# A change to a kernel

A Trainium2 kernel in raw Bass. Each change is traced through the code before it is run; then its result is given, and at the end why.

## The inputs

From the reference program:

~~~python
kernel_name = 'mk_vit_tower_cls_d1_tok_img768_r4_720362'
~~~

The reference program's inputs, by name, type and shape:

~~~text
x: float32 [16, 3, 96, 96]
cls_tok: float32 [1, 1, 192]
L0_tok_W_emb: float32 [768, 192]
L0_tok_b_emb: float32 [192]
L0_tok_pos_embedding: float32 [1, 37, 192]
L0_tok_cls_token: float32 [1, 1, 192]
L0_attn_qkv_w: float32 [576, 192]
L0_attn_out_w: float32 [192, 192]
L0_attn_anchor_q: float32 [1, 12, 192]
L0_attn_w_local: float32 []
L0_attn_w_stride: float32 []
L0_attn_w_global: float32 []
L0_ffn_Wg: float32 [192, 8]
L0_ffn_W1: float32 [8, 192, 768]
L0_ffn_b1: float32 [8, 768]
L0_ffn_W2: float32 [8, 768, 192]
L0_ffn_b2: float32 [8, 192]
~~~

## The kernel

This version passes the check below. Parts that the changes do not touch are left out, as marked.

~~~python
from contextlib import ExitStack
import numpy as np
import concourse.bass as bass
from concourse import mybir
F32 = mybir.dt.float32
F32R = mybir.dt.float32r
I32 = mybir.dt.int32
U32 = mybir.dt.uint32
ALU = mybir.AluOpType
ACT = mybir.ActivationFunctionType
AX = mybir.AxisListType
IMAGES = 16
CH, SIDE, PATCH = 3, 96, 16
GRID = SIDE // PATCH
D = 192
# ... lines 16 to 18 left out
GTOK = PER * SEQ
GROUPS = -(-IMAGES // PER)
HALF = D // 2
HEADS, HD = 12, 16
HH = HEADS // 2
ANCH = 12
HA = HH * ANCH
WIN, STRIDE = 12, 3
KS = 4
KCH = CH * PATCH * PATCH // 128
E, DF = 8, 768
FCH = DF // 128
TOP = 2
SLOTS = 128
REGION = -(-TOK // SLOTS)
EXTRA = (TOP * TOK - 1) // SLOTS
TILES = E + EXTRA
EMPTY = E * REGION
ROW = D + 2
# ... lines 38 to 45 stand in the diff
ROWS = IMAGES * GRID
# ... lines 47 to 71 left out
def constants():
# ... lines 73 to 97 left out
    put("expert", e)
    put("full", np.broadcast_to(np.arange(1, REGION) * SLOTS, (E, REGION - 1)))
    put("tile", np.broadcast_to(np.arange(EXTRA)[:, None], (EXTRA, E)))
    return c
def build(nc, x, cls_tok, w_emb, b_emb, pos_emb, cls0, qkv_w, out_w, anchor_q, w_loc, w_str, w_glo,
# ... lines 103 to 108 stand in the diff
                return stack.enter_context(nc.sbuf_tensor(name, shape, dt))
            return sb
        def sem(name):
            return ctx.enter_context(nc.semaphore(name))
        ps = [ctx.enter_context(nc.psum_tensor(f"ps{i}", [128, 512], F32)) for i in range(8)]
        sb = pool(ctx)
# ... lines 115 to 120 left out
        ones = sb("ones", [GTOK, 128])
# ... lines 122 to 128 left out
        woT = sb("woT", [HALF, 2, D])
# ... lines 130 to 139 left out
        best = sb("best", [GTOK, GROUPS, TOP])
# ... lines 141 to 147 stand in the diff
        sb = pool(attn)
        wT = sb("wT", [HALF, 2, 3 * D])
        aqT = sb("aqT", [HA, 2, HH, HD])
        aq = sb("aq", [HALF, 2, HA])
        aqs = sb("aqs", [GTOK, D])
# ... lines 153 to 162 left out
        sb = pool(emb)
# ... lines 164 to 172 left out
        sb = pool(attn)
# ... lines 174 to 188 left out
        qas = sb("qas", [HA, 2, 2, GTOK])
        reca = sb("reca", [HA, 2, 2, PER])
        attn.close()
        w2_ahead.close()
# ... lines 193 to 199 stand in the diff
        full = sb("full", [1, E, REGION - 1])
        tiles = sb("tiles", [1, 4, E])
# ... lines 202 to 210 stand in the diff
        def const(name):
            p, n = CONSTS[name]
            return cst[:p, OFF[name]:OFF[name] + n]
        ident = const("ident")
# ... lines 215 to 220 left out
        before = const("before")
# ... lines 222 to 228 left out
        anc_in = sem("anc_in")
# ... lines 230 to 235 stand in the diff
        sums_in = sem("sums_in")
        added = sem("added")
        xs_in = [sem(f"xs_in{i}") for i in range(NS)]
        out_done = sem("out_done")
        pe_patch_turned = sem("pe_patch_turned")
        pe_base = sem("pe_base")
        pe_weights_turned = sem("pe_weights_turned")
# ... lines 243 to 261 left out
        pe_tile_turned = sem("pe_tile_turned")
# ... lines 263 to 297 left out
        dv_w1_low = sem("dv_w1_low")
        dv_x_low = sem("dv_x_low")
# ... lines 300 to 307 left out
        ac_weights = sem("ac_weights")
        ac_anchor_sum = sem("ac_anchor_sum")
# ... lines 310 to 321 left out
        ac_w1_high = sem("ac_w1_high")
        ac_x_high = sem("ac_x_high")
        ac_hidden = sem("ac_hidden")
        ac_hidden_turned = sem("ac_hidden_turned")
        ac_answers = sem("ac_answers")
        gp = sem("gp")
        gp_anchors = sem("gp_anchors")
        gp_ktok_one = sem("gp_ktok_one")
# ... lines 330 to 340 stand in the diff
                "p b (i w) -> p w i b", w=GRID)[:, 3 * wh:3 * wh + 3]
# ... lines 342 to 353 left out
            return ps[7] if g >= 4 else ps[g % 2]
# ... lines 355 to 362 stand in the diff
            engine.wait_ge(pe_embedded, GROUPS)
        def attention_over(engine):
            engine.wait_ge(pe_heads, GROUPS)
        @block.sync
        def _(sp):
# ... lines 368 to 371 left out
            sp.dma_start(wemb[:], w_emb.rearrange("(k p) c -> p k c", p=128)).then_inc(wemb_in, 16)
            sp.dma_start(cst[:, 128:], consts[:, 128:]).then_inc(consts_in, 16)
            sp.wait_ge(dv_posb_zero, 1)
            sp.dma_start(posa[0:1, :], cls_tok.rearrange("a b d -> (a b) d")).then_inc(pos_in, 16)
            sp.dma_start(posa[1:SEQ, :], pos_emb[0]).then_inc(pos_in, 16)
            sp.dma_start(posb[1:2, :], cls0.rearrange("a b d -> (a b) d")).then_inc(pos_in, 16)
            sp.dma_start(posb[2:SEQ, :], b_emb.partition_broadcast(SEQ - 2)).then_inc(pos_in, 16)
            sp.dma_start(qkvw[:], qkv_w.rearrange("(r p) c -> p r c", p=HALF)).then_inc(qkvw_in, 16)
            sp.dma_start(outw[:], out_w.rearrange("(r p) c -> p r c", p=HALF)).then_inc(outw_in, 16)
            sp.dma_start(wgs[:], wg.rearrange("(i p) e -> p i e", p=HALF)).then_inc(wg_in, 16)
# ... lines 382 to 391 stand in the diff
            sp.dma_start(sums[TOK:], blank[:, 0:D]).then_inc(sums_in, 16)
            def load_w2(e):
# ... lines 394 to 416 stand in the diff
                sp.wait_ge(added, 16 * (j - NS + 1))
                load_tile(j)
            sp.wait_ge(added, 16 * TILES)
            flat = out.rearrange("b s d -> (b s) d")
            sp.dma_start(flat.rearrange("(q r) c -> q (r c)", q=IMAGES),
                         sums[0:TOK].rearrange("(q r) c -> q (r c)", q=IMAGES)).then_inc(out_done, 16)
            sp.wait_ge(out_done, 16)
        @block.tensor
        def _(pe):
# ... lines 426 to 429 left out
            def turn_patches(k):
                for wh in range(2):
# ... lines 432 to 442 left out
                    last.then_inc(pe_patch_turned, 1)
# ... lines 444 to 468 left out
            def turn_projections():
                pe.wait_ge(qkvw_in, 16)
                pe.wait_ge(ac_base, 1)
                for i in range(2):
                    for r3 in range(2):
# ... lines 474 to 476 left out
                        last.then_inc(pe_weights_turned, 1)
            def turn_anchors():
                pe.wait_ge(outw_in, 16)
                pe.wait_ge(ac_weights, 3)
                for i in range(2):
                    for r in range(2):
                        last = pe.transpose(ps[4][0:HALF, (2 * i + r) * HALF:(2 * i + r + 1) * HALF],
                                            outw[:, r, i * HALF:(i + 1) * HALF], ident[0:HALF, 0:HALF])
                last.then_inc(pe_weights_turned, 1)
                pe.wait_ge(gp_anchors, 2)
                pe.wait_ge(ac_weights, 4)
                for i in range(2):
                    anchors = aqT[:, i].rearrange("p h d -> p (h d)")
                    pe.transpose(ps[5][0:HALF, i * HA:(i + 1) * HA], anchors, ident[0:HA, 0:HA])
                    last = pe.matmul(ps[5][0:GTOK, 160 + i * HALF:160 + (i + 1) * HALF], ones[0:HA, 0:GTOK], anchors,
                                     start=True, stop=True)
                last.then_inc(pe_weights_turned, 1)
            def embed(g):
                pe.wait_ge(dv_embedded, g - 1)
                for k in range(KCH):
                    embed_part(g, k)
            def xhat_turn(g):
                t0, n, _ = group(g)
                pe.wait_ge(dv_xhat, g + 1)
                if g >= 4:
                    pe.wait_ge(dv_embedded, GROUPS)
                    pe.wait_ge(ac_xhat_turned, g)
                elif g >= 2:
                    pe.wait_ge(ac_xhat_turned, g - 1)
                for i in range(2):
                    last = pe.transpose(xhat_bank(g)[0:HALF, i * GTOK:i * GTOK + n],
                                        xn[0:n, g, i * HALF:(i + 1) * HALF], ident[0:n, 0:n])
# ... lines 509 to 521 stand in the diff
                elif g == 1:
# ... lines 523 to 562 left out
            def key_sums(g):
                t0, n, _ = group(g)
# ... lines 565 to 570 stand in the diff
                t0, n, _ = group(g)
                pe.wait_ge(ac_v, g + 1)
                for i in range(2):
                    last = pe.transpose(ps[3][0:HALF, i * GTOK:i * GTOK + n], ktok[0:n, g % KS, i * HALF:(i + 1) * HALF],
                                        ident[0:n, 0:n])
# ... lines 576 to 656 left out
            def places(g):
# ... lines 658 to 663 left out
                pe.matmul(ps[4][0:n, 0:E], ones[:, 0:n], run[:, g, :], start=False, stop=True).then_inc(pe_places, 1)
# ... lines 665 to 674 left out
            def output_biases(gs):
# ... lines 676 to 681 left out
                for g in gs:
# ... lines 683 to 690 stand in the diff
                    if 0 <= t - 3 < GROUPS:
# ... lines 692 to 723 left out
                if 1 <= t < GROUPS - 3:
                    embed(t + 3)
# ... lines 726 to 744 stand in the diff
                pe.wait_ge(ac_x_high, j + 1)
                pe.wait_ge(dv_x_low, j + 1)
# ... lines 747 to 760 stand in the diff
# ... lines 761 to 768 left out
            def answers(j, expert):
                if j >= 2:
                    pe.wait_ge(ac_answers, j - 1)
                pe.wait_ge(ac_hidden_turned, j + 1)
                pe.wait_ge(dv_hidden_turned, j + 1)
                for k in range(FCH):
                    last = pe.matmul(ps[6 + j % 2][:, 0:D], hidT[:, k, :],
                                     of_expert(w2s[:, :, k, :], expert),
# ... lines 777 to 779 left out
# ... lines 780 to 793 stand in the diff
# ... lines 794 to 808 left out
        def _(ve):
            links = [0]
            def link(ins):
                links[0] += 1
                ins.then_inc(dv, 1)
                ve.wait_ge(dv, links[0])
            ve.memset(ones[:], 1.0).then_inc(dv_one, 1)
# ... lines 816 to 820 left out
            for c in range(CH):
                ve.wait_ge(x_in[c], 16 * GRID)
                ve.tensor_copy(patch_rows(c, 0), image_rows(c, 0)).then_inc(dv_patch_rows, 1)
                for k in (2 * c, 2 * c + 1):
                    ve.wait_ge(pe_patch_turned, 2 * k + 1)
                    ve.tensor_copy(patches_of(0, k), turned(2 * k)).then_inc(dv_patches, 1)
            def blend():
                ve.wait_ge(wv_in, 48)
                link(ve.tensor_reduce(wv[:, 3:4], wv[:, 0:3], AX.X, ALU.max))
                ve.tensor_scalar(wvn[:, 0:3], wv[:, 0:3], wv[:, 3:4], None, ALU.subtract).then_inc(dv_band_diff, 1)
# ... lines 831 to 848 left out
            def embedded(g):
                n = group(g)[1]
                ve.wait_ge(pe_embedded, g + 1)
                ve.tensor_tensor(h[0:n, g, :], ps[6 + g % 2][0:n, 0:D], hbase[0:n, :], ALU.add).then_inc(dv_embedded, 1)
                ve.wait_ge(dv_embedded, g + 1)
                moments(g, n, h[0:n, g, :])
# ... lines 855 to 857 left out
# ... lines 858 to 864 stand in the diff
# ... lines 865 to 877 left out
            def scaled_queries(g):
                t0, n, _ = group(g)
                ve.tensor_tensor(prod[0:n, 2, :], qtok[0:n, g % 2, :], aqs[0:n, :], ALU.mult).then_inc(dv, 1)
                links[0] += 1
                ve.wait_ge(pe_key_sums, g + 1)
                ve.tensor_tensor(prod[0:n, 0:2, :], ps[4][0:n, 0:2 * D].rearrange("p (a c) -> p a c", a=2),
                                 qtok[0:n, g % 2, :].unsqueeze(1).broadcast_to([n, 2, D]), ALU.mult).then_inc(dv_key_sums, 1)
# ... lines 885 to 892 left out
                ve.tensor_tensor(qsc[0:n, g % 2].rearrange("p a (h d) -> p a h d", d=HD),
                                 qtok[0:n, g % 2, :].rearrange("p (h d) -> p h d", d=HD).unsqueeze(1).broadcast_to([n, 3, HEADS, HD]),
                                 den[0:n].unsqueeze(3).broadcast_to([n, 3, HEADS, HD]), ALU.mult).then_inc(dv_queries, 1)
# ... lines 896 to 900 left out
            def over_anchors(g):
# ... lines 902 to 909 left out
                for i in range(2):
                    ve.tensor_tensor(qas[:, g % 2, i, 0:n].rearrange("p (b s) -> p b s", s=SEQ),
                                     ps[0][0:HA, i * GTOK:i * GTOK + n].rearrange("p (b s) -> p b s", s=SEQ),
                                     r[:, i, :].unsqueeze(2).broadcast_to([HA, imgs, SEQ]), ALU.mult).then_inc(dv_anchored, 1)
            def own_blocks(g, m):
# ... lines 915 to 919 left out
                ve.tensor_tensor(kvb[:, g % 2, i, kind * PER:kind * PER + imgs, :],
                                 ps[5][0:HALF, 0:imgs * HALF].rearrange("p (b c) -> p b c", c=HALF),
                                 blk.unsqueeze(1).broadcast_to([HALF, imgs, HALF]), ALU.mult).then_inc(dv_keys_values, 1)
            def windows(g, m):
                t0, n, _ = group(g)
                ve.wait_ge(pe_scores, 4 * g + m + 1)
                ve.tensor_tensor(at[0:n, g % 2, 3 * m:3 * m + 3, 0:n],
                                 ps[6][0:n, 0:3 * n].rearrange("p (a s) -> p a s", a=3),
                                 band[0:n, 0:n].unsqueeze(1).broadcast_to([n, 3, n]), ALU.mult).then_inc(dv_windows, 1)
# ... lines 929 to 945 left out
            def route(g):
# ... lines 947 to 963 left out
                ve.tensor_tensor(diff[0:n, g, 0:1], best[0:n, g, 1:2], best[0:n, g, 0:1], ALU.subtract).then_inc(dv_diff, 1)
                ve.wait_ge(dv_diff, g + 1)
            def send(g):
# ... lines 967 to 976 left out
                ve.tensor_copy(row[0:n, g, :, D + 1].bitcast(U32),
                               const("number")[0:n, g:g + 1].broadcast_to([n, TOP])).then_inc(dv_row, 1)
                ve.wait_ge(dv_row, g + 1)
                link(ve.tensor_scalar(pick[0:n, 0, :], sel[0:n, g, 0, :], row[0:n, g, 0, D:D + 1], None, ALU.mult))
                ve.scalar_tensor_tensor(comb[0:n, g, :], sel[0:n, g, 1, :], row[0:n, g, 1, D:D + 1], pick[0:n, 0, :],
                                        ALU.mult, ALU.add).then_inc(dv_combine, 1)
                ve.wait_ge(dv_combine, g + 1)
# ... lines 984 to 993 stand in the diff
# ... lines 994 to 1026 left out
                if t < GROUPS:
# ... lines 1028 to 1033 stand in the diff
                    embedded(3)
# ... lines 1035 to 1037 left out
            send(GROUPS - 2)
# ... lines 1039 to 1054 stand in the diff
            link(ve.tensor_reduce(count, full[:], AX.X, ALU.add))
            link(ve.tensor_tensor(ge[:, 0, 0:E, :], count.unsqueeze(1).broadcast_to([1, E, E]),
                                  tri[0:1].rearrange("p (a b) -> p a b", a=E), ALU.mult))
# ... lines 1058 to 1068 left out
            def tokens_low(j):
# ... lines 1070 to 1077 stand in the diff
                t0, n, _ = group(g)
# ... lines 1079 to 1081 left out
            for j in range(TILES):
# ... lines 1083 to 1085 left out
                ve.tensor_scalar(hid[:, PASS:DF], ps[3][:, 0:PASS], 0.0, None, ALU.max).then_inc(dv_hidden, 1)
                if j + 2 < TILES:
                    tokens_low(j + 2)
                ve.wait_ge(pe_hidden_turned, 2 * j + 2)
# ... lines 1090 to 1097 stand in the diff
            for c in range(CH):
# ... lines 1099 to 1104 left out
            for c in range(CH):
                ac.wait_ge(x_in[c], 16 * GRID)
                ac.activation(patch_rows(c, 1), image_rows(c, 1), ACT.Copy).then_inc(ac_patch_rows, 1)
                for k in (2 * c, 2 * c + 1):
                    ac.wait_ge(pe_patch_turned, 2 * k + 2)
                    ac.activation(patches_of(1, k), turned(2 * k + 1), ACT.Copy).then_inc(ac_patches, 1)
# ... lines 1111 to 1115 left out
            ac.activation(hbase[:], ps[5][0:GTOK, 0:D], ACT.Copy).then_inc(ac_base, 1)
            ac.wait_ge(dv_eps, 1)
            def root(g, layer):
                t0, n, _ = group(g)
                ac.wait_ge(dv_moments, GROUPS * layer + g + 1)
                ac.activation(rstd[0:n, g:g + 1], mv[0:n, g, 1:2], ACT.Sqrt, bias=epsv[0:n, :]).then_inc(ac_root, 1)
            def xhat_out(g):
                t0, n, _ = group(g)
                ac.wait_ge(pe_xhat_turned, g + 1)
                ac.activation(xhT[:, :, t0:t0 + n],
                              xhat_bank(g)[0:HALF, 0:2 * GTOK].rearrange("p (i t) -> p i t", i=2)[:, :, 0:n],
                              ACT.Copy).then_inc(ac_xhat_turned, 1)
            root(0, 0)
            root(1, 0)
            for m in range(4):
                i, r3 = m // 2, m % 2
# ... lines 1132 to 1144 stand in the diff
                if g >= 2:
                    ac.wait_ge(pe_projected, g - 1)
                ac.activation(oT[:, g % 2, :, 0:n],
                              ps[7][0:HALF, 0:2 * GTOK].rearrange("p (i t) -> p i t", i=2)[:, :, 0:n], ACT.Copy).then_inc(ac_heads, 1)
            def spread(g):
# ... lines 1150 to 1159 left out
                ac.activation(own_columns(g, 0, imgs), by_image(ps[2][0:HALF, 2 * GTOK:4 * GTOK], n, imgs), ACT.Copy).then_inc(ac_strided_queries, 1)
# ... lines 1161 to 1163 left out
                ac.activation(qgT[:, g % 2, :, 0:n],
                              ps[1][0:HALF, 0:2 * GTOK].rearrange("p (i t) -> p i t", i=2)[:, :, 0:n], ACT.Copy).then_inc(ac_global_queries, 1)
# ... lines 1166 to 1169 left out
            def x2_out(g):
# ... lines 1171 to 1174 left out
                ac.activation(x2T[:, g % 2, :, 0:n],
# ... lines 1176 to 1188 stand in the diff
                    ac.wait_ge(pe_keys_turned, t)
                    if t - 1 >= 3:
                        ac.wait_ge(pe_scores, 4 * (t - 3))
                    ac.activation(kT[:, (t - 1) % 3, :, 0:n],
                                  ps[3][0:HALF, 0:2 * GTOK].rearrange("p (i t) -> p i t", i=2)[:, :, 0:n], ACT.Copy).then_inc(ac_keys_turned, 1)
# ... lines 1194 to 1197 left out
                if t == 3:
                    xhat_out(5)
# ... lines 1200 to 1202 left out
                if 0 <= t - 4 < GROUPS:
# ... lines 1204 to 1210 stand in the diff
                    weight(GROUPS - 2)
# ... lines 1212 to 1214 left out
                if 0 <= t - 3 < GROUPS:
# ... lines 1216 to 1220 left out
                    ac.activation(own_columns(g, 1, imgs), by_image(ps[0][0:HALF, 0:2 * GTOK], n, imgs), ACT.Copy).then_inc(ac_from_anchors, 1)
                if 0 <= t - 6 < GROUPS - 3:
                    weight(t - 6)
                if t < GROUPS:
# ... lines 1225 to 1229 left out
                    ac.wait_ge(pe_v, t + 1)
# ... lines 1231 to 1236 stand in the diff
                    root(t - 4, 1)
                if t >= GROUPS + 3:
                    weights_high(t - GROUPS - 2)
            weight(GROUPS - 1)
            weights_high(3)
            weights_high(4)
            combine_out(1)
            def tokens_high(j):
# ... lines 1245 to 1263 stand in the diff
                    ac.wait_ge(pe_hidden_turned, 2 * j - 1)
                ac.activation(hid[:, 0:PASS], ps[2][:, 0:PASS], ACT.Relu).then_inc(ac_hidden, 1)
                if j >= 1:
# ... lines 1267 to 1272 stand in the diff
                ac.activation(hidT[:, 0:3, :].rearrange("p k t -> p (k t)"), ps[4][:, 0:PASS], ACT.Copy).then_inc(ac_hidden_turned, 1)
            weigh(TILES - 1)
        @block.gpsimd
        def _(po):
            linked = {}
            for k, w in enumerate((w_loc, w_str, w_glo)):
                po.dma_start(wv[:, k:k + 1], w.partition_broadcast(GTOK)).then_inc(wv_in, 16)
            for i in range(2):
                po.dma_start(anc[0][:, i, :], anchor_q.rearrange("o a (b d) -> (o a b) d", d=HD)[i * HA:(i + 1) * HA, :]).then_inc(anc_in, 16)
            def link(ins, signal=gp):
                linked[id(signal)] = linked.get(id(signal), 0) + 1
                ins.then_inc(signal, 1)
                po.wait_ge(signal, linked[id(signal)])
            po.wait_ge(dv_anchors, 2)
            po.wait_ge(consts_in, 16)
            for i in range(2):
                link(po.tensor_tensor(aqT[:, i], anc[3][:, i, :].unsqueeze(1).broadcast_to([HA, HH, HD]),
                                      ablk.rearrange("p (a d) -> p a d", d=HD), ALU.mult), gp_anchors)
            link(po.memset(ktok[96:GTOK + 1], 1.0), gp_ktok_one)
            link(po.memset(blank[:, 0:D + 1], 0.0))
            link(po.tensor_copy(blank[:, D + 1:ROW].bitcast(U32), const("number")[:, GROUPS:GROUPS + 1]), gp_blank)
# ... lines 1294 to 1306 stand in the diff
                for k in range(TOP):
# ... lines 1308 to 1314 stand in the diff
                    copy_row(g - 4)
                po.wait_ge(ac_v, g + 1)
                if g >= 2:
                    po.wait_ge(pe_keys_values, 4 * (g - 1))
                for i in range(2):
                    v = vtok[0:n, g % 3, i * HALF:(i + 1) * HALF]
# ... lines 1321 to 1326 stand in the diff
                    po.wait_ge(pe_heads, g - 1)
                for hh in range(HH):
                    link(po.tensor_copy(
                        vexp[0:n, g % 2].rearrange("p (i a) c -> p i a c", i=2)[:, :, hh, hh * HD:(hh + 1) * HD],
# ... lines 1331 to 1349 stand in the diff
        "L0_attn_qkv_w", "L0_attn_out_w", "L0_attn_anchor_q", "L0_attn_w_local", "L0_attn_w_stride",
# ... lines 1351 to 1366 left out
~~~

## The check

Each version is built for the chip and then run in the instruction-level simulator with its race detector on. The run must end, and the outputs must be finite and agree with the reference within bounds. A version can fail by a data race, a semaphore race, a deadlock, NaN or inf, wrong values, a read of memory that it has not written, or a refusal by the build. The simulator fills memory that was never written with NaN and refuses most reads of bytes that still belong to an earlier tile.

## Change 1, to the kernel above

~~~diff
--- before.py
+++ after.py
@@ -38,8 +38,10 @@
 PASS = DF // 2
 AHEAD = 4
 WARM = 10
-GP_SPLITS = (0, 2, 3, 4, 5)
-DV_SPLITS = (1, 6, 7)
+HEAD = 128
+TAIL = D - HEAD
+BIAS_LO = 96
+END = BIAS_LO + 1
 NS = 6
 EPS_LN = 1e-5
 EPS_DEN = 1e-6
@@ -103,6 +105,7 @@
           wg, w1, b1, w2, b2, consts, out):
     sent = nc.dram_tensor("sent", (EMPTY + 1, SLOTS, ROW), F32).ap()
     sums = nc.dram_tensor("sums", (TOK + SLOTS, D), F32).ap()
+    halves = nc.dram_tensor("halves", (2, E, DF), F32).ap()
     with ExitStack() as ctx:
         def pool(stack):
             def sb(name, shape, dt=F32):
@@ -141,7 +144,10 @@
         place = sb("place", [GTOK, TOP])
         index = sb("index", [GTOK, GROUPS, TOP], U32)
         diff = sb("diff", [GTOK, GROUPS, 3])
-        w1s = sb("w1s", [HALF + 1, E, 2, DF])
+        w1s = sb("w1s", [128, E, 2, DF])
+        b1s = sb("b1s", [E, DF])
+        b1hi = sb("b1hi", [E, DF], F32R)
+        b1lo = sb("b1lo", [E, DF], F32R)
         w2_ahead = ctx.enter_context(ExitStack())
         pool(w2_ahead)("w2_ahead", [128, AHEAD, FCH, D])
         attn = ExitStack()
@@ -193,7 +199,7 @@
         moe = ctx.enter_context(ExitStack())
         sb = pool(moe)
         w2s = sb("w2s", [128, E, FCH, D])
-        w1hi = sb("w1hi", [HALF + 1, E, 2, DF], F32R)
+        w1hi = sb("w1hi", [128, E, 2, DF], F32R)
         cT = sb("cT", [E, TOK])
         first = sb("first", [GTOK, GROUPS, D])
         counts = sb("counts", [1, E])
@@ -202,9 +208,10 @@
         ge = sb("ge", [1, 2, EXTRA, E])
         tabf = sb("tabf", [1, 2, EXTRA])
         tab = sb("tab", [1, 2, EXTRA], I32)
-        xs = sb("xs", [SLOTS, NS, ROW])
-        xhi = sb("xhi", [HALF + 1, 2, 2, SLOTS], F32R)
-        xlo = sb("xlo", [HALF + 1, 2, 2, SLOTS], F32R)
+        xs = sb("xs", [SLOTS, NS, ROW + TAIL])
+        xhi = sb("xhi", [128, 2, 2, SLOTS], F32R)
+        xlo = sb("xlo", [128, 2, SLOTS], F32R)
+        xend = sb("xend", [END, 2, SLOTS], F32R)
         hid = sb("hid", [SLOTS, DF])
         hidT = sb("hidT", [128, FCH, SLOTS])
         ys = sb("ys", [SLOTS, 2, D])
@@ -230,6 +237,10 @@
         wv_in = sem("wv_in")
         wg_in = sem("wg_in")
         w1_in = sem("w1_in")
+        b1_in = sem("b1_in")
+        bias_out = sem("bias_out")
+        bias_in = sem("bias_in")
+        dup_in = sem("dup_in")
         w2_in = sem("w2_in")
         sent_blank = sem("sent_blank")
         sent_in = sem("sent_in")
@@ -330,11 +341,11 @@
         gp_blank = sem("gp_blank")
         gp_own = sem("gp_own")
         gp_route_zero = sem("gp_route_zero")
+        gp_bias_split = sem("gp_bias_split")
         gp_vexp_zero = sem("gp_vexp_zero")
         gp_masked_values = sem("gp_masked_values")
         gp_head_values = sem("gp_head_values")
         gp_row = sem("gp_row")
-        gp_w1_low = sem("gp_w1_low")
         block = ctx.enter_context(nc.Block())
         def patches_of(wh, k):
             return xT[:, k, :].rearrange("p (b s) -> p b s", s=SEQ)[:, :, 2:SEQ].rearrange(
@@ -355,8 +366,9 @@
         def by_image(bank, n, imgs):
             return bank.rearrange("p (i t) -> p i t", i=2)[:, :, 0:n].rearrange("p i (b s) -> p i b s", s=SEQ)
         w1lo = w1s[:].bitcast(F32R)
+        def patches_over(engine):
+            engine.wait_ge(pe_patch_turned, 2 * KCH)
         def turning_over(engine):
-            engine.wait_ge(pe_patch_turned, 2 * KCH)
             engine.wait_ge(pe_weights_turned, 6)
             engine.wait_ge(pe_base, 1)
         def embedding_over(engine):
@@ -382,10 +394,11 @@
             sp.dma_start(b2s[:], b2).then_inc(wg_in, 16)
             sp.wait_ge(x_in[CH - 1], 16 * GRID)
             sp.wait_ge(wemb_in, 16)
-            for e in range(E):
-                sp.dma_start(w1s[0:HALF, e], w1[e].rearrange("(i p) f -> p i f", p=HALF)).then_inc(w1_in, 16)
-            for i in range(2):
-                sp.dma_start(w1s[HALF:HALF + 1, :, i, :], b1.unsqueeze(0)).then_inc(w1_in, 16)
+            sp.dma_start(b1s[:], b1).then_inc(b1_in, 16)
+            sp.dma_start(w1s[TAIL:END, :, 1, :], b1.partition_broadcast(END - TAIL)).then_inc(b1_in, 16)
+            for e in range(0, E, 2):
+                sp.dma_start(w1s[:, e:e + 2, 0], w1[e:e + 2, 0:HEAD].rearrange("e p f -> p e f")).then_inc(w1_in, 16)
+                sp.dma_start(w1s[0:TAIL, e:e + 2, 1], w1[e:e + 2, HEAD:D].rearrange("e p f -> p e f")).then_inc(w1_in, 16)
             sp.wait_ge(gp_blank, 1)
             sp.dma_start(sent.rearrange("r p c -> p r c"),
                          blank[:].unsqueeze(1).broadcast_to([SLOTS, EMPTY + 1, ROW])).then_inc(sent_blank, 16)
@@ -394,23 +407,38 @@
                 sp.dma_start(w2s[:, e], w2[e].rearrange("(k p) c -> p k c", p=128)).then_inc(w2_in, 16)
             for e in range(AHEAD):
                 load_w2(e)
+            sp.wait_ge(gp_bias_split, 2)
+            sp.wait_ge(b1_in, 32)
+            sp.dma_start(halves[0], b1hi[:].bitcast(F32)).then_inc(bias_out, 16)
+            sp.dma_start(halves[1], b1lo[:].bitcast(F32)).then_inc(bias_out, 16)
+            sp.wait_ge(bias_out, 32)
+            sp.dma_start(w1s[TAIL:TAIL + 1, :, 1, :], halves[0:1]).then_inc(bias_in, 16)
+            sp.dma_start(w1s[BIAS_LO:END, :, 1, :], halves[1:2]).then_inc(bias_in, 16)
             attention_over(sp)
             for e in range(AHEAD, E):
                 load_w2(e)
+            def repeat_high(e):
+                sp.wait_ge(ac_w1_high, e + 1)
+                sp.dma_start(w1hi[TAIL:128, e, 1, :].bitcast(F32), w1hi[0:TAIL, e, 1, :].bitcast(F32)).then_inc(dup_in, 16)
+            for e in range(E - 2):
+                repeat_high(e)
             sp.wait_ge(sent_in, 16 * TOP * GROUPS)
             def load_tile(j):
                 if j < E:
                     source = sent[j * REGION]
                 else:
                     place_of = sp.value_load(tab[0:1, 1, j - E:j - E + 1], min_val=0, max_val=EMPTY)
-                    source = sent[bass.ds(place_of, 1)].rearrange("r p c -> p (r c)")
-                sp.dma_start(xs[:, j % NS, :], source).then_inc(xs_in[j % NS], 16)
+                    source = sent[bass.ds(place_of, 1)].rearrange("r p c -> (r p) c")
+                sp.dma_start(xs[:, j % NS, 0:D], source[:, 0:D]).then_inc(xs_in[j % NS], 16)
+                sp.dma_start(xs[:, j % NS, D:], source[:, HEAD:]).then_inc(xs_in[j % NS], 16)
             for j in range(NS):
                 load_tile(j)
             for g in range(GROUPS):
                 t0, n, _ = group(g)
                 sp.wait_ge(dv_first, g + 1)
                 sp.dma_start(sums[t0:t0 + n, :], first[0:n, g, :]).then_inc(sums_in, 16)
+            for e in range(E - 2, E):
+                repeat_high(e)
             sp.wait_ge(dv_tab, 1)
             for j in range(NS, TILES):
                 sp.wait_ge(pe_tile_turned, j - NS + 1)
@@ -509,13 +537,10 @@
                 last.then_inc(pe_xhat_turned, 1)
             turn_projections()
             xhat_turn(0)
-            embed(2)
-            turn_anchors()
-            xhat_turn(1)
             def project_qkv(g):
                 t0, n, _ = group(g)
                 if g == 0:
-                    pe.wait_ge(ac_weights, 6)
+                    pe.wait_ge(ac_weights, 4)
                 pe.wait_ge(ac_xhat_turned, g + 1)
                 if g >= 2:
                     pe.wait_ge(ac_strided_queries, g - 1)
@@ -565,6 +590,8 @@
                 pe.wait_ge(dv_features, g + 1)
                 if g >= 1:
                     pe.wait_ge(dv_key_sums, g)
+                else:
+                    pe.wait_ge(ac_weights, 6)
                 pe.matmul(ps[4][0:n, 0:D], band[:, 0:n], ktok[:, g % KS, :], start=True, stop=True)
                 pe.matmul(ps[4][0:n, D:2 * D], strided[0:n, 0:n], ktok[0:n, g % KS, :], start=True, stop=True).then_inc(pe_key_sums, 1)
             def turn_keys(g):
@@ -683,8 +710,9 @@
                     t0, n, _ = group(g)
                     pe.matmul(ps[(6, 7, 4)[g // 2]][0:n, (g % 2) * 256:(g % 2) * 256 + D], cT[:, t0:t0 + n], b2s[:],
                               start=True, stop=True).then_inc(pe_out_bias, 1)
-            pe.wait_ge(wg_in, 32)
             for t in range(GROUPS + 5):
+                if t == 3:
+                    pe.wait_ge(wg_in, 32)
                 if 0 <= t - 3 < GROUPS:
                     through_anchors(t - 3)
                 for m in range(4):
@@ -726,19 +754,22 @@
                 if t < GROUPS:
                     project_qkv(t)
                 if t == 0:
+                    turn_anchors()
+                    xhat_turn(1)
+                    embed(2)
                     embed(3)
             places(GROUPS - 1)
             pe.matmul(ps[0][0:1, 0:E], ones[:, 0:1], run[:, GROUPS, :], start=True, stop=True).then_inc(pe_counts, 1)
             turn_combine(range(4, GROUPS))
             output_biases(range(4, GROUPS))
             def turn_tokens(j):
-                pe.wait_ge(xs_in[j % NS], 16 * (j // NS + 1))
+                pe.wait_ge(xs_in[j % NS], 32 * (j // NS + 1))
                 if j >= 2:
                     pe.wait_ge(dv_x_low, j - 1)
-                for i in range(2):
-                    last = pe.transpose(ps[j % 2][0:HALF, i * SLOTS:(i + 1) * SLOTS],
-                                        xs[:, j % NS, i * HALF:(i + 1) * HALF], ident)
-                last.then_inc(pe_tile_turned, 1)
+                pe.transpose(ps[j % 2][:, 0:SLOTS], xs[:, j % NS, 0:HEAD], ident)
+                pe.transpose(ps[j % 2][:, SLOTS:2 * SLOTS],
+                             xs[:, j % NS, HEAD:D + TAIL],
+                             ident).then_inc(pe_tile_turned, 1)
             def of_expert(weights, expert):
                 return weights[:, bass.ds(expert, 1)].rearrange("p e f -> p (e f)")
             def hidden(j, expert):
@@ -747,14 +778,15 @@
                 for c in range(2):
                     if j >= 1:
                         pe.wait_ge(dv_hidden if c else ac_hidden, j)
-                    first_product = True
-                    for i in range(2):
-                        p = HALF + i
-                        for xx, ww in ((xhi, w1hi), (xlo, w1hi), (xhi, w1lo)):
-                            last = pe.matmul(ps[2 + c][:, 0:PASS], xx[0:p, j % 2, i, :],
-                                             of_expert(ww[0:p, :, i, c * PASS:(c + 1) * PASS], expert),
-                                             start=first_product, stop=(i == 1 and ww is w1lo))
-                            first_product = False
+                    cols = slice(c * PASS, (c + 1) * PASS)
+                    products = ((xhi[:, j % 2, 0, :], w1hi[:, :, 0, cols]),
+                                (xlo[:, j % 2, :], w1hi[:, :, 0, cols]),
+                                (xhi[:, j % 2, 0, :], w1lo[:, :, 0, cols]),
+                                (xhi[:, j % 2, 1, :], w1hi[:, :, 1, cols]),
+                                (xend[:, j % 2, :], w1lo[0:END, :, 1, cols]))
+                    for n, (xx, ww) in enumerate(products):
+                        last = pe.matmul(ps[2 + c][:, 0:PASS], xx, of_expert(ww, expert),
+                                         start=(n == 0), stop=(n == len(products) - 1))
                     last.then_inc(pe_hidden, 1)
             def turn_hidden(j):
                 if j >= 1:
@@ -780,14 +812,13 @@
             turn_tokens(0)
             turn_tokens(1)
             pe.wait_ge(gp_own, 1)
+            pe.wait_ge(bias_in, 32)
             experts = {}
             for j in range(TILES + 1):
                 if j < E:
                     pe.wait_ge(ac_w1_high, j + 1)
-                    if j in GP_SPLITS:
-                        pe.wait_ge(gp_w1_low, GP_SPLITS.index(j) + 1)
-                    else:
-                        pe.wait_ge(dv_w1_low, DV_SPLITS.index(j) + 1)
+                    pe.wait_ge(dv_w1_low, j + 1)
+                    pe.wait_ge(dup_in, 16 * (j + 1))
                     experts[j] = pe.value_load(own[0:1, j:j + 1], min_val=0, max_val=E - 1)
                 elif j < TILES:
                     if j == E:
@@ -858,7 +889,6 @@
             embedded(0)
             embedded(1)
             xhat(0)
-            embedded(2)
             xhat(1)
             def features(g):
                 t0, n, _ = group(g)
@@ -984,10 +1014,12 @@
             ve.wait_ge(gp_route_zero, 2)
             ve.wait_ge(consts_in, 16)
             ve.wait_ge(gp_ktok_one, 1)
-            turning_over(ve)
-            ve.wait_ge(ac_anchor_sum, 1)
+            patches_over(ve)
             for t in range(GROUPS + 5):
+                if t == 1:
+                    ve.wait_ge(ac_anchor_sum, 1)
                 if t == 3:
+                    turning_over(ve)
                     embedding_over(ve)
                 for m in range(4):
                     if 0 <= t - 3 < GROUPS:
@@ -1028,6 +1060,8 @@
                     features(t)
                 if 1 <= t < GROUPS - 3:
                     embedded(t + 3)
+                if t == 0:
+                    embedded(2)
                 if t < 3:
                     xhat(t + 2)
                 if t == 0:
@@ -1039,16 +1073,20 @@
             take_places(GROUPS - 1)
             send(GROUPS - 1)
             attention_over(ve)
-            for s in range(2):
-                link(ve.tensor_copy(xhi[HALF:HALF + 1, s, 1, :], ones[HALF:HALF + 1, :]))
-                link(ve.tensor_scalar(xlo[HALF:HALF + 1, s, 1, :], ones[HALF:HALF + 1, :], 0.0, None, ALU.mult))
+            link(ve.tensor_scalar(xend[TAIL:BIAS_LO], ones[TAIL:BIAS_LO, 0:2].unsqueeze(2).broadcast_to([BIAS_LO - TAIL, 2, SLOTS]),
+                                  0.0, None, ALU.mult))
+            for r in (TAIL, BIAS_LO):
+                link(ve.tensor_copy(xend[r:r + 1], ones[r:r + 1, 0:2].unsqueeze(2).broadcast_to([1, 2, SLOTS])))
             def weights_low(e):
                 ve.wait_ge(ac_w1_high, e + 1)
-                ve.tensor_tensor(w1lo[:, e], w1s[:, e], w1hi[:, e].bitcast(F32), ALU.subtract).then_inc(dv_w1_low, 1)
+                ve.tensor_tensor(w1lo[:, e, 0], w1s[:, e, 0], w1hi[:, e, 0].bitcast(F32), ALU.subtract)
+                ve.tensor_tensor(w1lo[0:TAIL, e, 1], w1s[0:TAIL, e, 1], w1hi[0:TAIL, e, 1].bitcast(F32),
+                                 ALU.subtract).then_inc(dv_w1_low, 1)
             ve.wait_ge(pe_counts, 1)
             ve.tensor_copy(counts[:], ps[0][0:1, 0:E]).then_inc(dv_count, 1)
-            weights_low(DV_SPLITS[0])
             ve.wait_ge(dv_count, 1)
+            weights_low(0)
+            weights_low(1)
             count, start, end, rest = (tiles[:, k, :] for k in range(4))
             link(ve.tensor_tensor(full[:], counts[:].unsqueeze(2).broadcast_to([1, E, REGION - 1]),
                                   const("full").rearrange("p (e r) -> p e r", e=E), ALU.is_gt))
@@ -1070,8 +1108,9 @@
                 ve.wait_ge(ac_x_high, j + 1)
                 if j >= 2:
                     ve.wait_ge(pe_hidden, 2 * (j - 1))
-                ve.tensor_tensor(xlo[0:HALF, j % 2], ps[j % 2][0:HALF, 0:2 * SLOTS].rearrange("p (i t) -> p i t", i=2),
-                                 xhi[0:HALF, j % 2].bitcast(F32), ALU.subtract).then_inc(dv_x_low, 1)
+                ve.tensor_tensor(xlo[:, j % 2, :], ps[j % 2][:, 0:SLOTS], xhi[:, j % 2, 0].bitcast(F32), ALU.subtract)
+                ve.tensor_tensor(xhi[TAIL:128, j % 2, 1, :], ps[j % 2][TAIL:128, SLOTS:2 * SLOTS],
+                                 xhi[TAIL:128, j % 2, 1].bitcast(F32), ALU.subtract).then_inc(dv_x_low, 1)
             tokens_low(0)
             tokens_low(1)
             for g in range(GROUPS):
@@ -1090,8 +1129,8 @@
                 if j >= 1:
                     ve.wait_ge(pe_answers, j)
                 ve.tensor_copy(hidT[:, 3:6, :].rearrange("p k t -> p (k t)"), ps[5][:, 0:PASS]).then_inc(dv_hidden_turned, 1)
-                if j + 1 < len(DV_SPLITS):
-                    weights_low(DV_SPLITS[j + 1])
+                if j + 2 < E:
+                    weights_low(j + 2)
         @block.scalar
         def _(ac):
             ac.dma_start(cst[:, 0:128], consts[:, 0:128]).then_inc(ident_in, 16)
@@ -1132,13 +1171,12 @@
                 ac.wait_ge(pe_weights_turned, m + 1)
                 ac.activation(wT[:, i, 288 * r3:288 * (r3 + 1)], ps[2 + m][0:HALF, 0:288], ACT.Copy).then_inc(ac_weights, 1)
             xhat_out(0)
-            root(2, 0)
-            ac.wait_ge(pe_weights_turned, 5)
-            ac.activation(woT[:].rearrange("p i c -> p (i c)"), ps[4][0:HALF, 0:2 * D], ACT.Copy).then_inc(ac_weights, 1)
-            ac.wait_ge(pe_weights_turned, 6)
-            ac.activation(aqs[:], ps[5][0:GTOK, 160:160 + D], ACT.Copy).then_inc(ac_anchor_sum, 1)
-            ac.activation(aq[:].rearrange("p i c -> p (i c)"), ps[5][0:HALF, 0:2 * HA], ACT.Copy).then_inc(ac_weights, 1)
-            xhat_out(1)
+            def anchors_out():
+                ac.wait_ge(pe_weights_turned, 5)
+                ac.activation(woT[:].rearrange("p i c -> p (i c)"), ps[4][0:HALF, 0:2 * D], ACT.Copy).then_inc(ac_weights, 1)
+                ac.wait_ge(pe_weights_turned, 6)
+                ac.activation(aqs[:], ps[5][0:GTOK, 160:160 + D], ACT.Copy).then_inc(ac_anchor_sum, 1)
+                ac.activation(aq[:].rearrange("p i c -> p (i c)"), ps[5][0:HALF, 0:2 * HA], ACT.Copy).then_inc(ac_weights, 1)
             def heads_out(g):
                 t0, n, _ = group(g)
                 ac.wait_ge(pe_heads, g + 1)
@@ -1176,13 +1214,14 @@
                               ps[1][0:HALF, 0:2 * GTOK].rearrange("p (i t) -> p i t", i=2)[:, :, 0:n],
                               ACT.Copy).then_inc(ac_x2_turned, 1)
             ac.wait_ge(dv_qx_zero, 1)
-            turning_over(ac)
+            patches_over(ac)
             def combine_out(c):
                 lo, hi = 4 * c * GTOK, (4 * GTOK, TOK)[c]
                 ac.wait_ge(pe_combine_turned, c + 1)
                 ac.activation(cT[:, lo:hi], ps[5][0:E, 0:hi - lo], ACT.Copy).then_inc(ac_combine_turned, 1)
             def weights_high(e):
-                ac.activation(w1hi[:, e], w1s[:, e], ACT.Copy).then_inc(ac_w1_high, 1)
+                ac.activation(w1hi[:, e, 0], w1s[:, e, 0], ACT.Copy)
+                ac.activation(w1hi[0:TAIL, e, 1], w1s[0:TAIL, e, 1], ACT.Copy).then_inc(ac_w1_high, 1)
             for t in range(GROUPS + 5):
                 if 0 <= t - 1 < GROUPS:
                     t0, n, _ = group(t - 1)
@@ -1204,7 +1243,7 @@
                     heads_out(t - 4)
                 if t == GROUPS + 3:
                     attention_over(ac)
-                    ac.wait_ge(w1_in, 16 * (E + 2))
+                    ac.wait_ge(w1_in, 16 * E)
                     weights_high(0)
                     root(GROUPS - 1, 1)
                     x2_out(GROUPS - 1)
@@ -1231,6 +1270,11 @@
                     if t >= 3:
                         ac.wait_ge(gp_head_values, HH * (t - 2))
                     ac.activation(vtok[0:n, t % 3, :], ps[3][0:n, 0:D], ACT.Copy).then_inc(ac_v, 1)
+                if t == 0:
+                    anchors_out()
+                    xhat_out(1)
+                    root(2, 0)
+                    turning_over(ac)
                 if t + 3 < GROUPS:
                     root(t + 3, 0)
                 if 0 <= t - 4 < GROUPS - 1:
@@ -1245,19 +1289,17 @@
                 ac.wait_ge(pe_tile_turned, j + 1)
                 if j >= 2:
                     ac.wait_ge(pe_hidden, 2 * (j - 1))
-                ac.activation(xhi[0:HALF, j % 2], ps[j % 2][0:HALF, 0:2 * SLOTS].rearrange("p (i t) -> p i t", i=2),
-                              ACT.Copy).then_inc(ac_x_high, 1)
+                ac.activation(xhi[:, j % 2], ps[j % 2][:, 0:2 * SLOTS].rearrange("p (i t) -> p i t", i=2), ACT.Copy)
+                ac.activation(xend[0:TAIL, j % 2, :], ps[j % 2][0:TAIL, SLOTS:2 * SLOTS], ACT.Copy).then_inc(ac_x_high, 1)
             def weigh(j):
                 ac.wait_ge(pe_answers, j + 1)
                 if j >= 2:
                     ac.wait_ge(added, 16 * (j - 1))
                 ac.activation(ys[:, j % 2, :], ps[6 + j % 2][:, 0:D], ACT.Copy,
-                              scale=xs[:, j % NS, D:D + 1]).then_inc(ac_answers, 1)
+                              scale=xs[:, j % NS, D + TAIL:D + TAIL + 1]).then_inc(ac_answers, 1)
             weights_high(5)
             tokens_high(0)
             tokens_high(1)
-            weights_high(6)
-            weights_high(7)
             for j in range(TILES):
                 ac.wait_ge(pe_hidden, 2 * j + 1)
                 if j >= 1:
@@ -1267,6 +1309,8 @@
                     weigh(j - 1)
                 if j + 2 < TILES:
                     tokens_high(j + 2)
+                if j + 6 < E:
+                    weights_high(j + 6)
                 ac.wait_ge(pe_hidden_turned, 2 * j + 1)
                 if j >= 1:
                     ac.wait_ge(pe_answers, j)
@@ -1294,13 +1338,13 @@
             link(po.tensor_copy(own[:], const("expert")), gp_own)
             link(po.memset(both[:], 0.0), gp_route_zero)
             link(po.memset(run[:, 0, :], 0.0), gp_route_zero)
+            po.wait_ge(b1_in, 32)
+            link(po.tensor_copy(b1hi[:], b1s[:]), gp_bias_split)
+            link(po.tensor_tensor(b1lo[:], b1s[:], b1hi[:].bitcast(F32), ALU.subtract), gp_bias_split)
             def copy_row(g):
                 n = group(g)[1]
                 po.wait_ge(dv_x2, g + 1)
                 link(po.tensor_copy(row[0:n, g, 1, 0:D], row[0:n, g, 0, 0:D]), gp_row)
-            def weights_low(e):
-                po.wait_ge(ac_w1_high, e + 1)
-                link(po.tensor_tensor(w1lo[:, e], w1s[:, e], w1hi[:, e].bitcast(F32), ALU.subtract), gp_w1_low)
             def scatter(g):
                 n = group(g)[1]
                 po.wait_ge(dv_row, g + 1)
@@ -1308,7 +1352,7 @@
                     po.indirect_dma_start(sent.rearrange("r p c -> (r p) c"),
                                           bass.IndirectOffsetOnAxis(ap=index[0:n, g, k:k + 1], axis=0),
                                           row[0:n, g, k, :], None).then_inc(sent_in, 16)
-            turning_over(po)
+            patches_over(po)
             for g in range(GROUPS):
                 t0, n, imgs = group(g)
                 if g >= 4:
@@ -1321,6 +1365,7 @@
                     link(po.tensor_tensor(vm[0:n, g % 2, i], v.unsqueeze(1).broadcast_to([n, 2 * PER, HALF]),
                                           vmask[0:n, :].unsqueeze(2).broadcast_to([n, 2 * PER, HALF]), ALU.mult), gp_masked_values)
                 if g == 0:
+                    turning_over(po)
                     embedding_over(po)
                     link(po.memset(vexp[:], 0.0), gp_vexp_zero)
                 if g >= 2:
@@ -1331,19 +1376,15 @@
                         vtok[0:n, g % 3].rearrange("p (i c) -> p i c", i=2)[:, :, hh * HD:(hh + 1) * HD]), gp_head_values)
             po.wait_ge(sent_blank, 16)
             for g in range(GROUPS - 4, GROUPS + 2):
-                if g == GROUPS - 1:
-                    weights_low(GP_SPLITS[0])
                 if g < GROUPS:
                     copy_row(g)
                 scatter(g - 2)
-            for e in GP_SPLITS[1:]:
-                weights_low(e)
             po.wait_ge(sums_in, 16 * (GROUPS + 1))
             for j in range(TILES):
                 po.wait_ge(ac_answers, j + 1)
                 if j >= 1:
                     po.wait_ge(added, 16 * j)
-                po.indirect_dma_start(sums, bass.IndirectOffsetOnAxis(ap=xs[:, j % NS, D + 1:ROW].bitcast(U32), axis=0),
+                po.indirect_dma_start(sums, bass.IndirectOffsetOnAxis(ap=xs[:, j % NS, D + TAIL + 1:].bitcast(U32), axis=0),
                                       ys[:, j % 2, :], None, compute_op=ALU.add).then_inc(added, 16)
             po.wait_ge(added, 16 * TILES)
 _INS = ["x", "cls_tok", "L0_tok_W_emb", "L0_tok_b_emb", "L0_tok_pos_embedding", "L0_tok_cls_token",
~~~

### Trace

1. The diff, hunk by hunk.
- Constants: HEAD=128, TAIL=64, BIAS_LO=96, END=97. The split tables go.
- DRAM `halves`. SBUF `w1s`/`w1hi` take 128 partitions. New `b1s`, `b1hi`, `b1lo`, `xend`. `xs` widens to ROW+TAIL=258, `xlo` halves.
- Semaphores `b1_in`, `bias_out`, `bias_in`, `dup_in`, `gp_bias_split` come in; `gp_w1_low` goes.
- `turning_over` is split and `patches_over` takes its early places.
- SP: new bias and w1 loads, bias round trip, `repeat_high`, two DMAs per tile.
- PE: `turn_anchors`, `xhat_turn(1)`, `embed(2)` move behind `project_qkv(0)`. The `wg_in` wait moves to t=3. Five products per hidden half.
- VE: `embedded(2)` moves into t=0; `xend` fill; `weights_low` covers every expert.
- ACT: `anchors_out` and `root(2,0)` move into t=0; `weights_high` becomes two instructions; experts 6 and 7 move into the tile loop.
- Pool: bias split added, low halves removed.

2. Shapes of the tile. A source row has 194 columns. `xs[:, j % NS, 0:D]` takes 192, and `D:` has 258-192=66, matching `source[:, HEAD:]` (194-128=66). Columns 192..255 repeat the tail, 256 is the weight, 257 the number. `scale=xs[..., D + TAIL:D + TAIL + 1]` and `ap=xs[:, ..., D + TAIL + 1:]` agree. The second transpose reads 128..255, so 128 columns; both land inside bank `ps[j % 2]`.

3. Arithmetic of the five products. Head: hi·hi, lo·hi, hi·lo. Tail: `xhi` slot 1 has hi in rows 0..63 and, after `tokens_low`, lo in rows 64..127, against w1hi repeated. `xend` has hi in rows 0..63, one in row 64, zero in 65..95, one in 96, against w1 low, bias high, plain bias, bias low. The sum is complete. Rows 65..95 of `w1s` have finite b1 from `partition_broadcast(END - TAIL)`, 33 rows for 64..96. No NaN arises.

4. Bias path. Is any read early? Pool waits `b1_in` 32 (both DMAs) and links its two operations. SP waits `gp_bias_split` 2 and `b1_in` 32, writes `halves`, waits `bias_out` 32, then reloads rows 64 and 96. PE waits `bias_in` 32. Every count is a full total, so this closes.

5. w1 loads: four pairs times two DMAs times 16 = 128 = `16 * E`, a full total. `weights_high` writes rows 0..127 of part 0 and 0..63 of part 1; `weights_low` covers the same rows. Bias rows are disjoint from them.

6. Do buffers turn safely? `tokens_high(j)` and `tokens_low(j)` wait `pe_hidden` 2(j-1), the end of `hidden(j-2)`, which covers `xhi`, `xlo` and `xend`. VE reads the PSUM bank after `ac_x_high` j+1, and `turn_tokens(j)` waits `dv_x_low` j-1. The `xend` constants use starts 64 and 96, linked, and precede `dv_x_low`. Closed.

7. Deadlock in the early reorder? PE at t=0: `project_qkv(0)` needs `ac_weights` 4, which ACT raises before the loop. `turn_anchors` then raises `pe_weights_turned` to 6, `xhat_turn(1)` needs `dv_xhat` 2, raised by VE before its loop. ACT at t=0 copies V, runs `anchors_out`, `xhat_out(1)`, `root(2,0)`; VE's `embedded(2)` needs `embed(2)`, which needs `dv_embedded` 1; `xhat(2)` follows root 2. `embedded(3)` comes next and feeds `root(3,0)`. No cycle in the printed lines. `key_sums(0)` waits `ac_weights` 6 before overwriting bank 4. Which attention buffers overlay the embedding pool is in left-out lines, so the later `turning_over` cannot be tested further.

8. Deadlock in the expert phase? SP's first six repeats need `ac_w1_high` 6, and ACT issues `weights_high(5)` before `tokens_high(0)`. Experts 6 and 7 come at ACT trips j=0 and 1, and SP's last repeats follow the dv_first stores. PE at j=6 needs `dup_in` 112; SP reaches it without needing tile 6. Closed.

9. Tile semaphore: two DMAs share `xs_in[j % NS]`, and PE waits `32 * (j // NS + 1)`, the total of all issued to that slot. Reload waits on `pe_tile_turned` and `added`. Closed.

10. The repeat semaphore. `repeat_high(e)` waits `ac_w1_high` e+1 and issues a DMA with `.then_inc(dup_in, 16)`. SP does not wait on `dup_in` before the next one. PE waits `dup_in` `16 * (j + 1)`: 16 at j=0, 32 at j=1, 128 at j=7. Can a different increment meet the first wait? DMAs 0 to 5 are all issued before tile 0 is loaded, as `for e in range(E - 2)` precedes `load_tile`, and nothing bounds DMA 0's completion before DMA 1's issue. The Trainium skill on DMA says each engine posts its +1 independently, that completion is not FIFO per issuing engine, and that with two DMAs in flight on one semaphore a wait for 16(k+1) can pass before DMA k has landed. By `dup_in` alone, 15 increments of DMA 0 and one of DMA 1 could satisfy the wait for 16, while a slice of `w1hi[64:128, 0, 1]` is not yet written.

11. Does another wait close it? PE's `xs_in` wait comes from later SP DMAs on the same queue, and the skill calls completion not FIFO per issuing engine; whether that wait covers the repeats is not settled here. `ac_w1_high` orders only the source rows; `dv_w1_low` concerns `w1s`; `bias_in` is earlier. For j=7 the wait is the full 128 and is sound; for j=0..6 it is intermediate. Other printed DMA waits take a total, a per-slot semaphore, or a chain such as `po.wait_ge(added, 16 * j)` before each next increment. `dup_in` has none of those.

12. Weighing: values, shapes and the traced waits hold. The likely fault is the partial wait on `dup_in`: several unordered DMAs increment one semaphore and PE waits on intermediate counts. If so, the ambiguity would lie in the wait itself, and the stale read of w1hi would be its consequence. The forecast is a semaphore race; some doubt remains over whether the simulator treats same-queue DMA increments as ordered.

Verdict before the run: it fails with a semaphore race (chance of passing: 33 in 100).

### Result

The version passed the check.

## Why change 1 passed

A near version deadlocked:

~~~text
DeadlockException: Deadlock detected!
simulate(): machine quiescent with 15 timeline(s) still parked — deadlock:
  Core 0: ACT waits for DVE, DVE waits for PE, PE waits for ACT.
  Core 0: ACT is stuck at I-4233 (Activation, kernel.py:1154): dv_moments (Sem166) is 2 and must be >= 3. DVE I-3232 (BNStatsAggregate, kernel.py:870) would add 1, but comes 2 instructions after I-3228,
~~~

From that version to this one (the hunks that bear on the fault; 5 others are left out):

~~~diff
--- before.py
+++ after.py
@@ -367,6 +367,7 @@
             return bank.rearrange("p (i t) -> p i t", i=2)[:, :, 0:n].rearrange("p i (b s) -> p i b s", s=SEQ)
         w1lo = w1s[:].bitcast(F32R)
+        def patches_over(engine):
+            engine.wait_ge(pe_patch_turned, 2 * KCH)
         def turning_over(engine):
-            engine.wait_ge(pe_patch_turned, 2 * KCH)
             engine.wait_ge(pe_weights_turned, 6)
             engine.wait_ge(pe_base, 1)
@@ -540,5 +541,5 @@
                 t0, n, _ = group(g)
                 if g == 0:
-                    pe.wait_ge(ac_weights, 6)
+                    pe.wait_ge(ac_weights, 4)
                 pe.wait_ge(ac_xhat_turned, g + 1)
                 if g >= 2:
@@ -590,4 +591,6 @@
                 if g >= 1:
                     pe.wait_ge(dv_key_sums, g)
+                else:
+                    pe.wait_ge(ac_weights, 6)
                 pe.matmul(ps[4][0:n, 0:D], band[:, 0:n], ktok[:, g % KS, :], start=True, stop=True)
                 pe.matmul(ps[4][0:n, D:2 * D], strided[0:n, 0:n], ktok[0:n, g % KS, :], start=True, stop=True).then_inc(pe_key_sums, 1)
@@ -1166,11 +1172,10 @@
                 ac.activation(wT[:, i, 288 * r3:288 * (r3 + 1)], ps[2 + m][0:HALF, 0:288], ACT.Copy).then_inc(ac_weights, 1)
             xhat_out(0)
-            root(2, 0)
-            ac.wait_ge(pe_weights_turned, 5)
-            ac.activation(woT[:].rearrange("p i c -> p (i c)"), ps[4][0:HALF, 0:2 * D], ACT.Copy).then_inc(ac_weights, 1)
-            ac.wait_ge(pe_weights_turned, 6)
-            ac.activation(aqs[:], ps[5][0:GTOK, 160:160 + D], ACT.Copy).then_inc(ac_anchor_sum, 1)
-            ac.activation(aq[:].rearrange("p i c -> p (i c)"), ps[5][0:HALF, 0:2 * HA], ACT.Copy).then_inc(ac_weights, 1)
-            xhat_out(1)
+            def anchors_out():
+                ac.wait_ge(pe_weights_turned, 5)
+                ac.activation(woT[:].rearrange("p i c -> p (i c)"), ps[4][0:HALF, 0:2 * D], ACT.Copy).then_inc(ac_weights, 1)
+                ac.wait_ge(pe_weights_turned, 6)
+                ac.activation(aqs[:], ps[5][0:GTOK, 160:160 + D], ACT.Copy).then_inc(ac_anchor_sum, 1)
+                ac.activation(aq[:].rearrange("p i c -> p (i c)"), ps[5][0:HALF, 0:2 * HA], ACT.Copy).then_inc(ac_weights, 1)
             def heads_out(g):
                 t0, n, _ = group(g)
@@ -1210,5 +1215,5 @@
                               ACT.Copy).then_inc(ac_x2_turned, 1)
             ac.wait_ge(dv_qx_zero, 1)
-            turning_over(ac)
+            patches_over(ac)
             def combine_out(c):
                 lo, hi = 4 * c * GTOK, (4 * GTOK, TOK)[c]
@@ -1266,4 +1271,9 @@
                         ac.wait_ge(gp_head_values, HH * (t - 2))
                     ac.activation(vtok[0:n, t % 3, :], ps[3][0:n, 0:D], ACT.Copy).then_inc(ac_v, 1)
+                if t == 0:
+                    anchors_out()
+                    xhat_out(1)
+                    root(2, 0)
+                    turning_over(ac)
                 if t + 3 < GROUPS:
                     root(t + 3, 0)
~~~

The easiest place to break was the start-up order of ACT and PE. The change puts `turn_anchors()`, `xhat_turn(1)` and `embed(2)` on PE's queue behind `project_qkv(0)`.

The near version had that order, but `project_qkv(0)` still waited for `ac_weights` 6. Counts 5 and 6 come from ACT's `woT` and `aq` copies. ACT reached them only after `root(2, 0)`, which waits for `dv_moments` 3. The message shows ACT stuck with `dv_moments` at 2. DVE's third moments need `pe_embedded` 3, hence `embed(2)`, still behind PE's wait. The message's ring of ACT, DVE and PE is this one. The PE wait is named by the lines, not by an instruction id.

Here `pe.wait_ge(ac_weights, 4)` asks only for the four `wT` copies made before ACT's loop. ACT runs `anchors_out()`, `xhat_out(1)`, `root(2, 0)` and `turning_over(ac)` after the V copy at t=0, and just before its loop `patches_over(ac)` stands in the place of `turning_over(ac)`. Lowering 6 to 4 drops the cover for banks 4 and 5. `key_sums(0)` restores bank 4's with `pe.wait_ge(ac_weights, 6)` before it writes `ps[4]`. The rule is code logic: an in-order queue must not wait on an increment that depends on its own later instructions.

The trace in hindsight. Step 12 went wrong as a forecast. From step 10 it took "SP does not wait on `dup_in` before the next one", with PE waiting for `16 * (j + 1)`, as something the check must report. The run reported nothing. What was assumed is that PE's `xs_in` waits, on later SP DMAs of the same queue, do not cover the repeats; step 12 itself left the order of same-queue increments in doubt.

The Trainium skill on DMA does say that a shared-semaphore wait can pass before an earlier transfer has landed. But the passing version still has these waits, each behind a full `xs_in` wait on later SP DMAs. Whether they fail on a chip is not run.

Step 7 visited the real risk and named `ac_weights` 4. It did not show that the old 6 would close a ring, and it left out `patches_over`. Its finding of no cycle was right. The counts in steps 2, 5 and 8 hold on recounting.

To carry over. When work moves later on one engine's queue, recheck each wait count in front of it against increments that need the moved work. Before a DMA ordering hazard taken from a skill page goes into a forecast, check whether the waiting engine has already waited for the full count of a later DMA on the same queue and the same DMA engines.
